# A change to a kernel

A Trainium2 kernel in raw Bass. Each change is traced through the code before it is run; then its result is given, and at the end why.

## The inputs

From the reference program:

~~~python
kernel_name = 'mk_sandwich_d2_jaxref_r8_917bb6'
~~~

The reference program's inputs, by name, type and shape:

~~~text
L0_attn_x: float32 [2, 1024, 256]
L0_attn_wq_codes: float32 [256, 2048]
L0_attn_wq_scales: float32 [8, 2048]
L0_attn_bq: float32 [2048]
L0_attn_wk_codes: float32 [256, 2048]
L0_attn_wk_scales: float32 [8, 2048]
L0_attn_bk: float32 [2048]
L0_attn_wv_codes: float32 [256, 2048]
L0_attn_wv_scales: float32 [8, 2048]
L0_attn_bv: float32 [2048]
L0_attn_wo_codes: float32 [2048, 256]
L0_attn_wo_scales: float32 [64, 256]
L0_attn_bo: float32 [256]
L0_ffn_gate_w: float32 [704, 256]
L0_ffn_up_w: float32 [704, 256]
L0_ffn_down_w: float32 [256, 704]
L0_ffn_gate_s: float32 [704]
L0_ffn_up_s: float32 [704]
L0_ffn_down_s: float32 [256]
L1_attn_w_attn: float32 [256, 768]
L1_attn_b_attn: float32 [768]
L1_attn_w_proj: float32 [256, 256]
L1_attn_b_proj: float32 [256]
L1_ffn_gate_w: float32 [16, 256]
L1_ffn_Wg: float32 [16, 256, 128]
L1_ffn_Wu: float32 [16, 256, 128]
L1_ffn_Wd: float32 [16, 128, 256]
L1_ffn_sWg: float32 [256, 256]
L1_ffn_sWu: float32 [256, 256]
L1_ffn_sWd: float32 [256, 256]
~~~

## The kernel

This version passes the check below. Parts that the changes do not touch are left out, as marked.

~~~python
from contextlib import ExitStack
import concourse.bass as bass
from concourse import mybir
F32 = mybir.dt.float32
F32R = mybir.dt.float32r
BF16 = mybir.dt.bfloat16
ALU = mybir.AluOpType
ACT = mybir.ActivationFunctionType
AX = mybir.AxisListType
P = 128
BATCH, SEQ, C = 2, 1024, 256
TOK = BATCH * SEQ
TT = TOK // P
KC = C // P
NB = 512
GT = NB // P
# ... lines 17 to 28 left out
class Count:
    def __init__(self, sem, base=0):
        self.sem, self.base, self.n = sem, base, 0
    def inc(self, ins):
        ins.then_inc(self.sem, 1)
        self.n += 1
    def wait(self, eng):
        eng.wait_ge(self.sem, self.base + self.n)
# ... lines 37 to 41 left out
class Stage:
    def __init__(self, nc, ctx, name):
        self.nc, self.ctx, self.name = nc, ctx, name
    def sb(self, n, shape, dt=F32):
        return self.ctx.enter_context(self.nc.sbuf_tensor(f"{self.name}_{n}", shape, dt))
    def halves(self, n, shape):
        return [self.sb(f"{n}_{h}", shape, F32R) for h in ("hi", "lo")]
    def sem(self, n):
        return self.ctx.enter_context(self.nc.semaphore(f"{self.name}_{n}"))
# ... lines 51 to 55 left out
def project(nc, out, stationary, moving):
    for kt in range(KC):
        ins = three_passes(nc, out, stationary(kt), moving(kt), start=kt == 0, stop=kt == KC - 1)
# ... lines 59 to 64 left out
def run_block(nc, *programs):
    with nc.Block() as block:
        @block.sync
        def _(sp):
# ... lines 69 to 71 left out
        def _(pool):
# ... lines 73 to 75 left out
        def _(pe):
# ... lines 77 to 79 left out
        def _(act):
# ... lines 81 to 83 left out
        def _(dve):
            for p in programs:
                p.vector(dve)
class Norm:
    groups = TT // GT
    sizes = dict(stats=TT * 6, mean_var=TT * 2, power=GT, veps=TT, neg_mean=TT, rstd=TT, offset=TT)
    def __init__(self, nc, ctx, k, name, *, x=None, load=False, out=None, bank=0, room, ahead=0):
        self.nc, self.k, self.x, self.load, self.out, self.bank = nc, k, x, load or x is None, out, bank
        self.ahead, self.meanwhile = ahead, nothing
        self.done = dict(gpsimd=ahead, scalar=ahead, vector=ahead)
        self.scalings = 0
        self.lag = 0 if x is None else 2
        st = Stage(nc, ctx, name)
# ... lines 97 to 104 left out
        self.loaded = [st.sem(f"loaded{g}") for g in range(self.groups if self.load else 0)]
        self.own, self.power_set, self.pool_own = (st.sem(n) for n in ("own", "power_set", "pool_own"))
        if x is not None:
            self.acc_stats, self.acc_ready, self.acc_normed = (st.sem(n) for n in ("acc_stats", "acc_ready", "acc_normed"))
        if out is None:
            self.x_stats, self.x_ready, self.x_normed = (st.sem(n) for n in ("x_stats", "x_ready", "x_normed"))
            self.turned, self.hi_done, self.lo_done = (st.sem(n) for n in ("turned", "hi_done", "lo_done"))
        else:
            self.x_final, self.stored = st.sem("x_final"), st.sem("stored")
# ... lines 114 to 121 left out
    def sync(self, sp):
        if self.load:
            for g in range(self.ahead, self.groups):
# ... lines 125 to 131 left out
    def last_groups(self):
        return range(max(self.ahead, self.groups - self.lag), self.groups)
# ... lines 134 to 141 left out
    def early_gpsimd(self, pool, g):
        if self.x is not None:
            self.scale_and_offset(pool, g, self.acc_stats, self.acc_ready)
        if g >= self.ahead + self.lag:
# ... lines 146 to 152 left out
    def gpsimd(self, pool):
        if not self.done["gpsimd"]:
            self.prepare(pool)
        for g in range(self.done["gpsimd"], self.groups):
# ... lines 157 to 170 left out
    def normalise(self, src, g, done):
# ... lines 172 to 174 left out
        ins.then_inc(done, 1)
# ... lines 176 to 189 left out
    def early_vector(self, dve, g):
        if self.x is not None:
            self.statistics(dve, self.k.acc, g, self.acc_stats)
        if g >= self.ahead + self.lag:
            self.add_up(dve, g - self.lag)
    def early_scalar(self, act, g):
# ... lines 196 to 198 left out
        if g >= self.ahead + self.lag:
# ... lines 200 to 206 left out
    def take_hi(self, act, g):
        if self.out is None:
            act.wait_ge(self.turned, g + 1)
            self.nc.scalar.activation(self.k.xT[0][:, :, g * NB:(g + 1) * NB], self.banks(g), ACT.Copy).then_inc(self.hi_done, 1)
    def take_lo(self, dve, g):
        if self.out is None:
            dve.wait_ge(self.hi_done, g + 1)
            hi, lo = (h[:, :, g * NB:(g + 1) * NB] for h in self.k.xT)
            self.nc.vector.tensor_tensor(lo, self.banks(g), hi.bitcast(F32), ALU.subtract).then_inc(self.lo_done, 1)
    def turn(self, pe, g):
# ... lines 217 to 219 left out
        for kt in range(KC):
            for j, t in enumerate(self.tiles(g)):
                ins = self.nc.tensor.transpose(self.banks(g)[:, kt, j * P:(j + 1) * P],
                                               self.k.acc[:, t, kt * P:(kt + 1) * P], self.k.ident[:])
        ins.then_inc(self.turned, 1)
    def tensor(self, pe):
        if self.out is None:
            for g in range(self.groups):
                if g and g == self.ahead:
                    self.meanwhile(pe)
                self.turn(pe, g)
    def rest_of_acc(self, dve):
        for g in range(self.done["vector"], self.groups):
            self.early_vector(dve, g)
        self.done["vector"] = self.groups
    def rest(self):
        return Program(nothing, nothing, nothing, self.rest_of_acc, nothing)
    def scalar(self, act):
        for g in range(self.ahead):
            self.take_hi(act, g)
        for g in range(self.done["scalar"], self.groups):
# ... lines 241 to 243 left out
        for g in range(self.ahead, self.groups):
            self.take_hi(act, g)
    def vector(self, dve):
        for g in range(self.ahead):
            self.take_lo(dve, g)
        for g in range(self.done["vector"], self.groups):
# ... lines 250 to 252 left out
        for g in range(self.ahead, self.groups):
            self.take_lo(dve, g)
HP = 2
WQKV = 3 * KC * HP * D0
WO = HP * C
ST = SEQ // P
QG = ST // GT
def attention0_stage(nc, k, name, ins, after):
# ... lines 261 to 263 left out
    qk_uses, v_uses = HP * 2 * SEQ // NB, ST * HP * D0 // NB
    uses = qk_uses + 2 * tiles
    passes = H0 // HP
    scale_rows = FP4_BLOCK
    with ExitStack() as ctx:
        st = Stage(nc, ctx, name)
# ... lines 270 to 276 left out
        bias_o_in, ident_in = st.sem("bias_o_in"), st.sem("ident_in")
# ... lines 278 to 282 left out
        prob = st.sb("prob", [P, 2, SEQ])
        v_whole = scales[:, 0:2 * NB].rearrange("p (a n) -> p a n", a=2)
        norm = Norm(nc, ctx, k, "norm0", room=prob[:, 0, :])
        bias_o = prob[:, 1, 0:C]
        probT = st.halves("probT", [P, 2, ST, NB])
        o = st.halves("o", [P, NB])
# ... lines 289 to 291 left out
        landed, staged_free, w_ready, wo_ready = (st.sem(n) for n in ("landed", "staged_free", "w_ready", "wo_ready"))
        ring_full, ring_hi, ring_free = (st.sem(n) for n in ("ring_full", "ring_hi", "ring_free"))
        scale_set = st.sem("scale_set")
        v_full, v_taken, v_hi_done, v_done = (st.sem(n) for n in ("v_full", "v_taken", "v_hi_done", "v_done"))
        score_full, max_ready, exp_done = (st.sem(n) for n in ("score_full", "max_ready", "exp_done"))
        o_full, o_hi_done, o_done = (st.sem(n) for n in ("o_full", "o_hi_done", "o_done"))
        out_full, out_done, own, split = (st.sem(n) for n in ("out_full", "out_done", "own", "split"))
# ... lines 299 to 306 left out
        def qk_chunk(n):
            return n // (SEQ // NB) % 2, n // (2 * SEQ // NB), n % (SEQ // NB)
        OUT_AT = (2, 4)
        NORM_ACC_DVE, NORM_ACC_ACT, NORM_X_DVE, NORM_X_ACT = (2, 4), (9, 10), (11, 12), (13, 14)
        def halves(eng, projections, attend, begin_norm=None):
            projections(0, 0, first=True)
            with eng.Fori(0, passes - 1) as m:
# ... lines 314 to 316 left out
            attend(passes - 1, 0)
            projections(passes - 1, 1)
            attend(passes - 1, 1, begin_norm)
        @block.sync
        def _(sp):
# ... lines 322 to 345 left out
            with sp.Fori(0, passes) as m:
                sp.wait_ge(staged_free, m + 1)
                load(m)
            sp.wait_ge(staged_free, passes + 1)
            for g in range(after.ahead):
# ... lines 351 to 353 left out
        def _(pool):
            pool.nop().then_inc(staged_free, 1)
# ... lines 356 to 359 left out
            for _ in range(2):
                pool.nop().then_inc(v_done, 1)
# ... lines 362 to 394 left out
            with pool.Fori(0, passes - 1) as m:
# ... lines 396 to 398 left out
                pool.nop().then_inc(staged_free, 1)
                split_weights(m + 1)
            pool.wait_ge(wo_ready, passes)
            pool.nop().then_inc(staged_free, 1)
            v_lo(passes - 1)
            after.prepare(pool)
            for g in range(after.ahead):
                after.early_gpsimd(pool, g)
            for g in range(after.ahead):
                after.scale_x(pool, g)
            after.early_gpsimd(pool, after.ahead)
            after.done["gpsimd"] = after.ahead + 1
        @block.tensor
        def _(pe):
# ... lines 413 to 415 left out
            def project_qk(half, b, some):
                for n in some:
                    which, head, c = qk_chunk(n)
                    cols = slice(head * D0, (head + 1) * D0)
                    tokens = slice(b * SEQ + c * NB, b * SEQ + (c + 1) * NB)
# ... lines 421 to 424 left out
                    project(nc, qk_bank(n), lambda kt: [h[:, which, kt, cols] for h in w],
                            lambda kt: [h[:, kt, tokens] for h in k.xT]).then_inc(ring_full, 1)
            def project_v(half, b, n):
# ... lines 428 to 431 left out
                for j in range(2):
                    t = b * ST + 2 * n + j
                    mm = project(nc, v_bank(n)[:, j * HP * D0:(j + 1) * HP * D0],
                                 lambda kt: [h[:, kt, t * P:(t + 1) * P] for h in k.xT],
                                 lambda kt: [h[:, 2, kt, :] for h in w])
                mm.then_inc(v_full, 1)
            def score(half, i):
                head, t = i // ST, i % ST
                pe.wait_ge(exp_done, half * tiles + i + 1)
                for c in range(SEQ // NB):
                    mm = three_passes(nc, scores(i)[:, c, :], [h[:, head, t * P:(t + 1) * P] for h in q],
                                      [h[:, head, c * NB:(c + 1) * NB] for h in key])
                mm.then_inc(score_full, 1)
            def turn(half, i):
                pe.wait_ge(exp_done, half * tiles + i + 3)
                for half_tile in range(2):
                    use = turn_use(i, half_tile)
                    take_ring(half, use)
                    for j in range(GT):
                        kt = half_tile * GT + j
                        mm = nc.tensor.transpose(ring(use)[:, j * P:(j + 1) * P], prob[:, i % 2, kt * P:(kt + 1) * P], k.ident[:])
                    mm.then_inc(ring_full, 1)
            def weighted_v(half, g, part):
                head = g // QG
                if part == 0:
                    pe.wait_ge(ring_free, half * uses + turn_use((g + 1) * GT - 1, 1) + 3)
                    if g == groups - 1:
                        pe.wait_ge(exp_done, half * tiles + tiles - 1 + 2)
# ... lines 460 to 464 left out
                for kt in range(part * n, (part + 1) * n):
                    mm = three_passes(nc, o_bank(g), [h[:, kt, head * D0:(head + 1) * D0] for h in v],
                                      [h[:, g % 2, kt, :] for h in probT], start=kt == 0, stop=kt == ST - 1)
                if part == GT - 1:
                    mm.then_inc(o_full, 1)
            def output(half, g, part):
# ... lines 471 to 474 left out
                for j in range(2):
                    t = part * 2 + j
                    mm = three_passes(nc, out_bank[:, j * C:(j + 1) * C], [h[:, t * P:(t + 1) * P] for h in o],
                                      [h[:, g // QG, :] for h in wo])
                mm.then_inc(out_full, 1)
# ... lines 480 to 520 left out
            for part in range(2):
                output(passes * BATCH - 1, groups - 1, part)
        @block.scalar
        def _(act):
            for _ in range(2):
                act.nop().then_inc(exp_done, 1)
            norm.scalar(act)
            def exp(half, i):
# ... lines 529 to 531 left out
                nc.scalar.activation(prob[:, i % 2, :], scores(i).rearrange("p a b -> p (a b)"), ACT.Exp,
                                     bias=neg_max[:, i % 2:i % 2 + 1],
                                     accum_out=total[:, i:i + 1]).then_inc(exp_done, 1)
            def projections(m, b, first=False):
                half = m * BATCH + b
                for n in range(qk_uses):
                    which, head, c = qk_chunk(n)
                    act.wait_ge(ring_full, half * uses + n + 1)
                    nc.scalar.activation((q, key)[which][0][:, head, c * NB:(c + 1) * NB], qk_bank(n), ACT.Identity,
# ... lines 541 to 543 left out
            def attend(m, b, beside=None):
                half = m * BATCH + b
                for i in range(tiles):
                    g, j = i // GT, i % GT
                    for half_tile in range(2):
                        use = turn_use(i, half_tile)
                        act.wait_ge(ring_full, half * uses + use + 1)
                        nc.scalar.activation(
                            probT[0][:, g % 2, half_tile * GT:(half_tile + 1) * GT, j * P:(j + 1) * P],
# ... lines 553 to 567 left out
            def begin_norm(i):
                if i in NORM_ACC_ACT:
                    after.early_scalar(act, NORM_ACC_ACT.index(i))
                if i in NORM_X_ACT:
                    after.normalise_x(act, NORM_X_ACT.index(i))
            halves(act, projections, attend, begin_norm)
            after.early_scalar(act, after.ahead)
            after.done["scalar"] = after.ahead + 1
        @block.vector
        def _(dve):
            for _ in range(2):
                dve.nop().then_inc(ring_free, 1)
            dve.nop().then_inc(o_done, 1)
            dve.nop().then_inc(out_done, 1)
# ... lines 582 to 605 left out
            def projections(m, b, first=False):
                half = m * BATCH + b
                for n in range(qk_uses):
                    if not first and n in OUT_AT:
                        add_up(half - 1, (b - 1) % BATCH, groups - 1, OUT_AT.index(n))
# ... lines 611 to 614 left out
                    to = [h[:, head, c * NB:(c + 1) * NB] for h in (q, key)[which]]
# ... lines 616 to 618 left out
            def attend(m, b, beside=None):
                half = m * BATCH + b
                for i in range(tiles):
# ... lines 622 to 624 left out
                    for half_tile in range(2):
                        use = turn_use(i, half_tile)
                        dve.wait_ge(ring_hi, half * uses + use + 1)
                        to = [h[:, g % 2, half_tile * GT:(half_tile + 1) * GT, j * P:(j + 1) * P] for h in probT]
# ... lines 629 to 646 left out
            def begin_norm(i):
                if i in NORM_ACC_DVE:
                    dve.wait_ge(out_done, (passes * BATCH - 1) * groups * 2 + 1)
                    after.early_vector(dve, NORM_ACC_DVE.index(i))
                if i in NORM_X_DVE:
                    after.add_up(dve, NORM_X_DVE.index(i))
            halves(dve, projections, attend, begin_norm)
            dve.wait_ge(out_done, passes * BATCH * groups * 2 - 1)
            after.early_vector(dve, after.ahead)
            after.done["vector"] = after.ahead + 1
            for part in range(2):
                add_up(passes * BATCH - 1, BATCH - 1, groups - 1, part)
def mlp_stage(nc, ctx, k, name, w_dram, n_chunks, before, after, *, hidden_scales=None, out_scale=None, weigh=None,
# ... lines 660 to 662 left out
    per_chunk = TOK // NB
    pair = 2 * per_chunk
    last = n_chunks // 2 - 1
    st = Stage(nc, ctx, name)
    staged = st.sb("staged", [P, 2, cols])
    w_hi, w_lo = st.halves("w", [P, 2, cols])
    gate_act = st.sb("gate_act", [P, 2, NB])
    hidden = st.sb("hidden", [P, 2, NB])
    hid_hi, hid_lo = st.halves("hid", [P, 2, NB])
    landed = [st.sem(f"landed{n}") for n in range(2)]
    staged_free, hi_split, w_ready = (st.sem(n) for n in ("staged_free", "hi_split", "w_ready"))
    gate_full, up_full, silu_done, prod_done = (st.sem(n) for n in ("gate_full", "up_full", "silu_done", "prod_done"))
    hi_done, lo_done, down_full, acc_done = (st.sem(n) for n in ("hi_done", "lo_done", "down_full", "acc_done"))
    if hidden_scales is not None:
        scales = st.sb("scales", [P, 2, n_chunks])
        gate_scale = st.sb("gate_scale", [P, 2])
        scales_in, scale_set = st.sem("scales_in"), st.sem("scale_set")
    if out_scale is not None:
        row = st.sb("row", [P, C])
        row_in, scaled = st.sem("row_in"), st.sem("scaled")
# ... lines 683 to 697 left out
    def gate_up(pe, m, s):
        e, c = s // per_chunk % 2, s % per_chunk
        step = m * pair + s
        tokens = slice(c * NB, (c + 1) * NB)
        if c == 0:
            pe.wait_ge(w_ready, m * 2 + s // per_chunk + 1)
        x = lambda kt: [h[:, kt, tokens] for h in k.xT]
        pe.wait_ge(before.lo_done, c + 1)
        pe.wait_ge(silu_done, step + 1)
        project(nc, gate_bank(s), lambda kt: [w[:, e, kt * IM:(kt + 1) * IM] for w in (w_hi, w_lo)],
                x).then_inc(gate_full, 1)
        pe.wait_ge(prod_done, step + 1)
        project(nc, up_bank(s), lambda kt: [w[:, e, cols_up + kt * IM:cols_up + (kt + 1) * IM]
# ... lines 711 to 741 left out
    def first_banks(act):
        for _ in range(2):
            act.nop().then_inc(silu_done, 1)
    def scalar(act):
# ... lines 746 to 767 left out
        after.done["scalar"] = per_chunk - 1
    def gpsimd(pool):
        for _ in range(2):
            pool.nop().then_inc(lo_done, 1)
# ... lines 772 to 783 left out
        after.done["gpsimd"] = per_chunk - 1
    def split_weights(dve, m, e):
# ... lines 786 to 795 left out
        dve.nop().then_inc(staged_free, 1)
    def first_weights(dve):
        for _ in range(2):
            dve.nop().then_inc(prod_done, 1)
        for _ in range(4):
            dve.nop().then_inc(acc_done, 1)
# ... lines 802 to 804 left out
    def vector(dve):
# ... lines 806 to 853 left out
        after.done["vector"] = per_chunk
    if early_steps:
        before.meanwhile = first_steps
    return Program(first_loads, nothing, first_banks, first_weights, nothing), Program(sync, tensor, scalar, vector, gpsimd)
def route_stage(nc, ctx, k, name, router_dram, weigh, before):
    st = Stage(nc, ctx, name)
# ... lines 860 to 866 left out
    landed, own, r_ready, logits_full, score_ready = (
        st.sem(n) for n in ("landed", "own", "r_ready", "logits_full", "score_ready"))
    def sync(sp):
        sp.dma_start(router[:], router_dram).then_inc(landed, 16)
    def logits(pe, tiles):
        for t in tiles:
            if t % GT == 0:
                pe.wait_ge(before.lo_done, t // GT + 1)
            ins = project(nc, k.psum[:, 0, t * N_EXPERT:(t + 1) * N_EXPERT],
                          lambda kt: [h[:, kt, t * P:(t + 1) * P] for h in k.xT],
                          lambda kt: [r[:, kt, :] for r in (r_hi, r_lo)])
        return ins
    ahead = before.ahead * GT
    def first_logits(pe):
        pe.wait_ge(r_ready, 1)
        logits(pe, range(ahead))
    before.meanwhile = first_logits
    def tensor(pe):
        logits(pe, range(ahead, TT)).then_inc(logits_full, 1)
# ... lines 886 to 910 left out
        link.step(dve, nc.vector.tensor_scalar(rest[:], rest[:], 0.0, None, ALU.is_lt))
        link.step(dve, nc.vector.tensor_tensor(rest[:], rest[:], score[:], ALU.mult))
        link.step(dve, nc.vector.tensor_tensor(weigh[:, N_SHARED * TT:].rearrange("p (e t) -> p t e", t=TT), rest[:],
                                               factor[:].unsqueeze(2).broadcast_to([P, TT, N_EXPERT]), ALU.mult))
    return (Program(sync, nothing, nothing, vector, nothing), Program(nothing, tensor, scalar, nothing, nothing),
            (find_best, take_best, sum_best, weigh_best))
HG = 4
HEAD_ROWS = P // HG
STACK = 64
N_SHIFT = 2 * GT
def attention1_stage(nc, k, name, ins, before, after):
    passes = H1 // HG
    chunks = SEQ // NB
    pairs = HG // 2
    half_steps = [(c, kt, h) for c in range(chunks) for kt in range((c + 1) * GT) for h in range(HG)]
    half_pieces = [(c, t, part, 2 * pair + i) for c in range(chunks) for pair in range(pairs)
                   for t in range(c * GT, (c + 1) * GT) for part in range(c + 1) for i in range(2)]
    assert len(half_steps) == len(half_pieces)
    HALF = len(half_steps)
    PASS = BATCH * HALF
    STEPS, HALVES = passes * PASS, passes * BATCH
    LEAD_SCORES, LEAD_MAX, FIRST = 3, 40, 16
    chunk_start = [half_steps.index((c, 0, 0)) for c in range(chunks)] + [HALF]
    stack_jobs = [(c, pair, which) for c in range(chunks) for pair in range(pairs) for which in range(2)]
    N_STACK = len(stack_jobs)
    PROJ_STEPS, STACK_STEPS = (0, 16), (3, 4, 7, 9, 20, 22, 35, 38)
    PROLOGUE_USES = chunks + N_STACK
    V_USES = TT * C // NB
    V_STEPS = range(2 - LEAD_MAX, 2 - LEAD_MAX + 4 * V_USES, 4)
    SCORE_BANKS, PROBS = 3, 6
    def misc_jobs(g):
        half, r = g // HALF, g % HALF
        jobs = []
        for c in range(chunks):
            of = (g + LEAD_MAX - 2) // HALF
            if (g + LEAD_MAX - 2) % HALF == chunk_start[c + 1] % HALF:
                of -= int(c == chunks - 1)
                if 0 <= of < HALVES:
                    jobs.append(("maxima", of, c))
        if g in V_STEPS:
            jobs.append(("v", 0, V_STEPS.index(g)))
        if g >= 0 and r in PROJ_STEPS and half + 1 < HALVES:
            jobs.append(("project", half + 1, PROJ_STEPS.index(r)))
# ... lines 954 to 960 stand in the diff
    first_use, uses = {}, PROLOGUE_USES
    for g in range(-LEAD_MAX, STEPS + FIRST):
        first_use[g] = uses
        uses += len(misc_jobs(g))
# ... lines 965 to 974 stand in the diff
        with eng.Fori(0, passes - 1) as m:
            for g in range(FIRST, FIRST + PASS):
                step(m, g)
        for g in range(STEPS - PASS + FIRST, STEPS + FIRST):
            step(0, g)
    with ExitStack() as ctx:
        st = Stage(nc, ctx, name)
        w_in = st.sb("w_in", [P, KC * P])
        w = st.halves("w", [P, KC, P])
        wv = st.halves("wv", [P, KC, C])
        wp = st.halves("wp", [P, passes, C])
        bias_in, bias = st.sb("bias_in", [P, 1]), st.sb("bias", [P, 1])
        to_stack = st.sb("to_stack", [P, 2 * 2 * pairs, P], F32R)
        one = st.sb("one", [P, 1])
        masks = st.sb("masks", [P, 2, P], BF16)
        ident_b = st.sb("ident_b", [P, P], BF16)
        tile_rows = st.sb("tile_rows", [P, GT, P])
        sum_rows = st.sb("sum_rows", [P, HG])
        q = [[st.sb(f"q_{b}{h}", [P, SEQ], F32R) for h in range(HG)] for b in range(BATCH)]
        key = [[st.sb(f"key_{b}{h}", [P, SEQ], F32R) for h in range(HG)] for b in range(BATCH)]
        qk = st.halves("qk", [P, chunks, NB])
        v_all = st.sb("v_all", [P, TT, C])
        v = [st.sb(f"v_{b}", [P, ST, HG, 2 * D1]) for b in range(BATCH)]
        peaks = st.sb("peaks", [P, 2, HALF])
        peak = st.sb("peak", [P, HG, GT])
        shift = st.sb("shift", [P, HG, STACK + N_SHIFT])
        probT = st.sb("probT", [P, PROBS, NB])
        o = st.sb("o", [P, chunks, NB])
        over_sum = st.sb("over_sum", [P, GT * HG])
        wide = st.sb("wide", [P, GT * HG, HEAD_ROWS])
        factor = wide[:].rearrange("p a b -> p (a b)")
        y = st.halves("y", [P, NB])
        wv_in, early = factor, probT[:].rearrange("p a b -> p (a b)")
        wp_in = early[:, 0:passes * C]
        bias_v = early[:, passes * C:(passes + 1) * C]
        bias_y = early[:, (passes + 2) * C:(passes + 3) * C]
        masks_in = early[:, (passes + 1) * C:(passes + 2) * C].rearrange("p (a b) -> p a b", b=P)
        to_stack_in = early[:, (passes + 3) * C:(passes + 3) * C + 4 * pairs * P]
        consts, landed, w_free, w_ready, split = (
            st.sem(n) for n in ("consts", "landed", "w_free", "w_ready", "split"))
        to_stack_ready = st.sem("to_stack_ready")
        prepared, zeroed, ones_set, wv_ready, wp_ready = (st.sem(n) for n in ("prepared", "zeroed", "ones_set", "wv_ready", "wp_ready"))
        max_full, max_free, peak_done, shift_ready, shifted = (
# ... lines 1018 to 1024 stand in the diff
        max_bank = lambda n: k.psum[:, n % 2, :]
        score_bank = lambda g: k.psum[:, 2 + g % SCORE_BANKS, :]
        o_bank = k.psum[:, 5, :]
        misc_bank = lambda n: k.psum[:, 6 + n % 2, :]
        stack_rows = lambda h: slice(h % 2 * STACK, (h % 2 + 1) * STACK)
        shift_rows = lambda h: slice(0, N_SHIFT) if h % 2 else slice(STACK, STACK + N_SHIFT)
        other_rows = lambda h: slice(0, STACK) if h % 2 else slice(STACK, P)
        shift_cols = lambda h: slice(STACK, STACK + N_SHIFT) if h % 2 else slice(0, STACK + N_SHIFT)
        chunk = lambda c: slice(c * NB, (c + 1) * NB)
        def wait_misc(eng, m, use):
            eng.wait_ge(misc_free[use % 2], m * (USES // 2) + use // 2 + 1)
        def wait_read(eng, m, use):
            eng.wait_ge(misc_free[use % 2], m * (USES // 2) + use // 2 + 2)
        @block.sync
        def _(sp):
            before.sync(sp)
            for to, n in ((to_stack_in, "to_stack"), (wv_in, "w_v"), (masks_in, "masks"),
                          (tile_rows[:], "tile_rows"), (sum_rows[:], "sum_rows"), (wp_in, "w_proj")):
# ... lines 1043 to 1045 left out
            with sp.Fori(0, passes) as m:
# ... lines 1047 to 1050 left out
        def _(pool):
            for _ in range(chunks):
                pool.nop().then_inc(y_ready, 1)
            pool.nop().then_inc(w_free, 1)
# ... lines 1055 to 1057 left out
            def halve(whole, parts, ready, n):
                width = whole.shape[1]
                nc.gpsimd.tensor_tensor(parts[0], whole, one[:].broadcast_to([P, width]), ALU.mult).then_inc(split, 1)
                pool.wait_ge(split, n)
                nc.gpsimd.tensor_tensor(parts[1], whole, f32(parts[0]), ALU.subtract).then_inc(ready, 1)
            def split_weights(m, at):
                pool.wait_ge(landed, (m + at + 1) * 32)
                if at:
                    pool.wait_ge(qk_lo, (m + at) * BATCH * chunks)
                nc.gpsimd.tensor_tensor(bias[:], bias_in[:], one[:], ALU.mult)
                halve(w_in[:], [flat(h[:]) for h in w], w_ready, m + at + (3 if at else 1))
                pool.wait_ge(w_ready, m + at + 1)
                pool.nop().then_inc(w_free, 1)
            def out_operand(m, half, c, use):
                at = m * BATCH * chunks * 2 + (chunks * half + c) * 2
                wait_read(pool, m, use)
                nc.gpsimd.tensor_tensor(factor, o[:, c, :], factor, ALU.mult).then_inc(y_split, 1)
                pool.wait_ge(y_split, at + 1)
                nc.gpsimd.tensor_tensor(y[0][:], factor, one[:].broadcast_to([P, NB]), ALU.mult).then_inc(y_split, 1)
# ... lines 1077 to 1082 stand in the diff
                    pool.wait_ge(weighed, m * PASS + (half - 1) * HALF + SCORE_BANKS)
                nc.gpsimd.tensor_tensor(
                    v[b][:, :, :, 0:D1],
                    v_all[:, b * ST:(b + 1) * ST, bass.ds((m + half // BATCH) * HG * D1, HG * D1)].rearrange("p t (h d) -> p t h d", d=D1),
                    one[:].unsqueeze(2).unsqueeze(3).broadcast_to([P, ST, HG, D1]), ALU.mult).then_inc(v_ready, 1)
# ... lines 1088 to 1096 stand in the diff
                        pool.wait_ge(inverted, m * BATCH * chunks + half * chunks + c + 1)
                        nc.gpsimd.tensor_tensor(wide[:], over_sum[:].unsqueeze(2).broadcast_to([P, GT * HG, HEAD_ROWS]),
                                                one[:].unsqueeze(2).broadcast_to([P, GT * HG, HEAD_ROWS]), ALU.mult).then_inc(widened, 1)
                        pool.wait_ge(widened, m * BATCH * chunks + half * chunks + c + 1)
                    if kind == "spread":
                        out_operand(m, half, c, first_use[g] + n)
                if g in NORM_ACC_POOL:
                    after.early_gpsimd(pool, NORM_ACC_POOL.index(g))
                if g in NORM_X_POOL:
                    after.scale_x(pool, NORM_X_POOL.index(g))
            before.gpsimd(pool)
            split_weights(0, 0)
            pool.wait_ge(consts, 128)
            halve(wv_in, [flat(h[:]) for h in wv], wv_ready, 2)
            halve(wp_in, [flat(h[:]) for h in wp], wp_ready, 3)
            pool.wait_ge(wp_ready, 1)
            pads = [(key[0][h], rows(h), value) for h in range(HG) for rows, value in ((other_rows, 0.0), (shift_rows, 1.0))]
            for h in range(HG):
                pads += [(q[1][h], other_rows(h), 0.0), (key[1][h], other_rows(h), 0.0), (key[1][h], shift_rows(h), 1.0)]
# ... lines 1116 to 1124 left out
        def _(pe):
            def maxima_scores(m, n):
                half, (c, t, part, h) = n // HALF, half_pieces[n % HALF]
                b = half % BATCH
                rows = stack_rows(h)
                keys = slice(part * NB, min((part + 1) * NB, (t + 1) * P))
                bank = max_bank(n)[:, 0:keys.stop - keys.start]
                if part == 0 and t % GT == 0 and h % 2 == 0:
                    pe.wait_ge(stacked, m * BATCH * N_STACK * 2 + (half * N_STACK + stack_jobs.index((c, h // 2, 1)) + 1) * 2)
                pe.wait_ge(max_free, m * PASS + n + 1)
                own = keys.stop == (t + 1) * P
                mm = nc.tensor.matmul(bank, q[b][h][rows, t * P:(t + 1) * P], key[b][h][rows, keys], start=True, stop=not own)
                if own:
                    mm = nc.tensor.matmul(bank[:, -P:], ident_b[:], masks[:, 0, :], start=False, stop=True)
                mm.then_inc(max_full, 1)
            def scores(m, g):
                half, (c, kt, h) = g // HALF, half_steps[g % HALF]
                b = half % BATCH
                q0 = max(0, kt - c * GT) * P
                if g == 0:
                    pe.wait_ge(ones_set, 1 + 2 * HG)
                if kt == 0:
# ... lines 1147 to 1155 stand in the diff
                q0 = max(0, kt - c * GT) * P
# ... lines 1157 to 1163 stand in the diff
                                     stop=kt == (c + 1) * GT - 1).then_inc(weighed, 1)
            def project_qk(m, half, c, bank):
                pe.wait_ge(w_ready, m + half // BATCH + 1)
                tokens = slice(half % BATCH * SEQ + c * NB, half % BATCH * SEQ + (c + 1) * NB)
                return project(nc, bank, lambda kt: [x[:, kt, :] for x in w], lambda kt: [x[:, kt, tokens] for x in k.xT])
            def stack(m, half, j, bank):
                c, pair, which = stack_jobs[j]
                pe.wait_ge(qk_lo, m * BATCH * chunks + half * chunks + c + 1)
                for part in range(2):
                    mm = nc.tensor.matmul(bank, to_stack[:, (which * pairs + pair) * 2 + part, :], qk[part][:, c, :],
                                          start=part == 0, stop=part == 1)
                return mm
            def shared(m, g):
                for n, (kind, half, c) in enumerate(misc_jobs(g)):
                    use = first_use[g] + n
                    misc = misc_bank(use)
                    wait_misc(pe, m, use)
                    at = half * chunks + c
                    if kind == "project":
                        mm = project_qk(m, half, c, misc)
                    elif kind == "stack":
                        mm = stack(m, half, c, misc)
                    elif kind == "v":
                        pe.wait_ge(wv_ready, 1)
                        for j in range(2):
                            t = 2 * c + j
                            mm = project(nc, misc[:, j * C:(j + 1) * C], lambda kt: [x[:, kt, t * P:(t + 1) * P] for x in k.xT],
                                         lambda kt: [x[:, kt, :] for x in wv])
                    elif kind == "maxima":
                        pe.wait_ge(shift_ready, m * BATCH * chunks + at + 1)
                        for h in range(HG):
                            cols = shift_cols(h)
                            mm = nc.tensor.transpose(misc[0:cols.stop - cols.start, h * P:(h + 1) * P], shift[:, h, cols], k.ident[:])
                    elif kind == "sums":
                        pe.wait_ge(o_done, m * BATCH * chunks + at + 2)
                        for t in range(GT):
                            mm = nc.tensor.matmul(misc[:, t * HG:(t + 1) * HG], o[:, c, t * P:(t + 1) * P], sum_rows[:],
                                                  start=True, stop=True)
                    elif kind == "spread":
                        pe.wait_ge(widened, m * BATCH * chunks + at + 1)
                        for t in range(GT):
                            mm = nc.tensor.matmul(
# ... lines 1206 to 1208 left out
                    else:
                        pe.wait_ge(y_ready, m * BATCH * chunks + at + 1 + chunks)
                        for j in range(2):
                            t = 2 * int(kind == "out1") + j
                            mm = three_passes(nc, misc[:, j * C:(j + 1) * C], [x[:, t * P:(t + 1) * P] for x in y],
                                              [x[:, bass.ds(m + half // BATCH, 1), :].squeeze(1) for x in wp])
                    mm.then_inc(misc_full, 1)
            def step(m, g):
                if 0 <= g + LEAD_SCORES < STEPS:
                    scores(m, g + LEAD_SCORES)
                if g + LEAD_MAX < STEPS:
                    maxima_scores(m, g + LEAD_MAX)
                shared(m, g)
                if 0 <= g < STEPS and g % HG == HG - 1:
# ... lines 1223 to 1226 left out
            for use in range(PROLOGUE_USES):
                wait_misc(pe, 0, use)
                if use < chunks:
                    project_qk(0, 0, use, misc_bank(use)).then_inc(misc_full, 1)
                else:
                    stack(0, 0, use - chunks, misc_bank(use)).then_inc(misc_full, 1)
# ... lines 1233 to 1236 left out
        def _(act):
            for _ in range(SCORE_BANKS):
                act.nop().then_inc(exp_done, 1)
            act.nop().then_inc(o_done, 1)
# ... lines 1241 to 1243 left out
            def take_stack(m, half, j, use):
# ... lines 1245 to 1251 left out
                act.nop().then_inc(misc_free[use % 2], 1)
            def exp(m, g):
                c, kt, _ = half_steps[g % HALF]
                q0 = max(0, kt - c * GT) * P
                act.wait_ge(weighed, m * PASS + g + 1)
                act.wait_ge(scores_full, m * PASS + g + 1)
                nc.scalar.activation(probT[:, g % PROBS, q0:], score_bank(g)[:, q0:], ACT.Exp,
                                     scale=float(D1) ** -0.5).then_inc(exp_done, 1)
            def copy_o(m, half, c):
                act.wait_ge(y_ready, m * BATCH * chunks + half * chunks + c + 1)
                act.wait_ge(weighed, m * PASS + half * HALF + chunk_start[c + 1] + PROBS)
                nc.scalar.activation(o[:, c, :], o_bank, ACT.Copy).then_inc(o_done, 1)
            def step(m, g):
                half, r = g // HALF, g % HALF
                if 0 <= g + LEAD_SCORES < STEPS:
                    exp(m, g + LEAD_SCORES)
                if 0 <= g < STEPS and r == chunk_start[1]:
# ... lines 1269 to 1271 left out
                for n, (kind, of, j) in enumerate(misc_jobs(g)):
                    use = first_use[g] + n
# ... lines 1274 to 1277 left out
                    if kind == "spread":
                        act.wait_ge(misc_full, m * USES + use + 1)
                        nc.scalar.activation(factor, misc_bank(use), ACT.Copy).then_inc(misc_free[use % 2], 1)
                if g in NORM_ACC_ACT:
                    after.early_scalar(act, NORM_ACC_ACT.index(g))
                if g in NORM_X_ACT:
                    after.normalise_x(act, NORM_X_ACT.index(g))
            for _ in range(PROBS):
                act.nop().then_inc(weighed, 1)
            before.scalar(act)
            for h in range(HG):
                rows = other_rows(h)
                zeros = q[0][h][rows].rearrange("p (t n) -> p t n", n=P)
                done = nc.scalar.activation(zeros, k.ident[rows].unsqueeze(1).broadcast_to(list(zeros.shape)), ACT.Copy,
                                            scale=0.0)
            done.then_inc(zeroed, 1)
            act.wait_ge(w_ready, 1)
            for use in range(PROLOGUE_USES):
                if use < chunks:
                    take_projection(0, 0, use, use)
                else:
                    take_stack(0, 0, use - chunks, use)
            timeline(act, step)
        @block.vector
        def _(dve):
            for _ in range(2):
                dve.nop().then_inc(max_free, 1)
            for n in range(2):
                dve.nop().then_inc(misc_free[n], 1)
            def take_max(m, n):
                half, (c, t, part, h) = n // HALF, half_pieces[n % HALF]
                width = min(NB, (t + 1) * P - part * NB)
                dve.wait_ge(max_full, m * PASS + n + 1)
                nc.vector.tensor_reduce(peaks[:, half % 2, n % HALF:n % HALF + 1], max_bank(n)[:, 0:width], AX.X, ALU.max,
                                        negate=True).then_inc(max_free, 1)
                if n % HALF + 1 in chunk_start:
                    take_shift(m, half, c, n)
            def take_shift(m, half, c, n):
# ... lines 1316 to 1319 left out
                dve.wait_ge(max_free, m * PASS + n + 3)
                if c == 0:
                    nc.vector.tensor_copy(by_head(peak[:]), of_chunk[:, :, :, :, 0]).then_inc(peak_done, 1)
                else:
                    for pair in range(pairs):
                        done = nc.vector.tensor_tensor(peak[:, 2 * pair:2 * pair + 2, :], of_chunk[:, pair, :, :, 0],
                                                       of_chunk[:, pair, :, :, 1], ALU.min)
                    done.then_inc(peak_done, 1)
                base = m * BATCH * chunks * 2 + (half * chunks + c) * 2
                dve.wait_ge(peak_done, base + 1)
                nc.vector.tensor_copy(hi.bitcast(F32R), peak[:]).then_inc(peak_done, 1)
                dve.wait_ge(peak_done, base + 2)
                nc.vector.tensor_tensor(lo, peak[:], hi, ALU.subtract).then_inc(shift_ready, 1)
            def take_lo(m, half, c, use):
                n = m * BATCH * chunks + half * chunks + c + 1
# ... lines 1335 to 1338 left out
                dve.nop().then_inc(misc_free[use % 2], 1)
            def place_maxima(m, g, h):
                for n, (kind, half, c) in enumerate(misc_jobs(g)):
                    if kind == "maxima":
                        use, rows = first_use[g] + n, shift_rows(h)
# ... lines 1344 to 1348 left out
                        if h == HG - 1:
                            dve.wait_ge(shifted, m * BATCH * chunks * HG + (half * chunks + c + 1) * HG)
                            dve.nop().then_inc(misc_free[use % 2], 1)
            def shared(m, g):
                for h in range(HG):
                    if g - h >= -LEAD_MAX:
                        place_maxima(m, g - h, h)
                for n, (kind, half, c) in enumerate(misc_jobs(g)):
                    use = first_use[g] + n
                    misc = misc_bank(use)
                    if kind in ("spread", "stack"):
# ... lines 1360 to 1362 left out
                        continue
                    if kind == "maxima":
                        continue
                    dve.wait_ge(misc_full, m * USES + use + 1)
                    b, at = half % BATCH, half * chunks + c
                    if kind == "v":
                        nc.vector.tensor_tensor(
                            v_all[:, 2 * c:2 * c + 2, :], misc.rearrange("p (t n) -> p t n", t=2),
                            bias_v.unsqueeze(1).broadcast_to([P, 2, C]), ALU.add).then_inc(misc_free[use % 2], 1)
                    elif kind == "sums":
                        nc.vector.reciprocal(over_sum[:], misc[:, 0:GT * HG]).then_inc(inverted, 1)
                        dve.wait_ge(inverted, m * BATCH * chunks + at + 1)
                        dve.nop().then_inc(misc_free[use % 2], 1)
                    else:
                        t = b * ST + c * GT + 2 * int(kind == "out1")
                        nc.vector.tensor_tensor(k.acc[:, t:t + 2, :], k.acc[:, t:t + 2, :],
                                                misc.rearrange("p (t n) -> p t n", n=C), ALU.add).then_inc(misc_free[use % 2], 1)
            def step(m, g):
                if g + LEAD_MAX < STEPS:
# ... lines 1382 to 1388 stand in the diff
            before.rest_of_acc(dve)
            before.vector(dve)
            dve.wait_ge(consts, 128)
            nc.vector.tensor_copy(to_stack[:].rearrange("p a b -> p (a b)"), to_stack_in).then_inc(to_stack_ready, 1)
            nc.vector.tensor_copy(masks[:], masks_in)
            nc.vector.tensor_copy(ident_b[:], k.ident[:]).then_inc(prepared, 1)
            nc.vector.memset(shift[:], 0.0)
            dve.wait_ge(zeroed, 1)
            for c in range(chunks):
                take_lo(0, 0, c, c)
            nc.vector.tensor_copy(k.acc[:], bias_y.unsqueeze(1).broadcast_to([P, TT, C]))
            for b in range(BATCH):
                nc.vector.memset(v[b][:, :, :, D1:], 1.0)
            timeline(dve, step)
def build(nc, ins, out):
    with ExitStack() as ctx:
        k = Core()
        def sb(n, s, d=F32):
            return ctx.enter_context(nc.sbuf_tensor(n, s, d))
# ... lines 1408 to 1411 left out
        k.psum = ctx.enter_context(nc.psum_tensor("psum", [P, 8, NB], F32))
        k.x = sb("x_sb", [P, TT, C])
        half = TT // GT // BATCH
        room = sb("room_sb", [P, sum(Norm.sizes.values())])[:]
        norm1 = Norm(nc, ctx, k, "norm1", x=k.x, room=room, load=True, bank=4, ahead=half)
        norm2 = Norm(nc, ctx, k, "norm2", x=k.x, room=room)
        norm3 = Norm(nc, ctx, k, "norm3", x=k.x, room=room, bank=4, ahead=half)
# ... lines 1419 to 1431 left out
def kernel(**inputs):
# ... lines 1433 to 1438 left out
    def chunks(gate, up, down):
# ... lines 1440 to 1449 left out
    arrays["ffn0_w"] = chunks(*(pad_hidden(given[f"L0_ffn_{n}_w"]).T for n in ("gate", "up")),
# ... lines 1451 to 1454 left out
    passes = H1 // HG
    qk = w_attn[:, :2 * C].reshape(KC, P, 2, passes, HG * D1)
    arrays["w_attn"] = qk.transpose(3, 1, 0, 2, 4).reshape(passes, P, KC * P)
    arrays["b_qk"] = b_attn[:2 * C].reshape(2, passes, HG * D1).transpose(1, 0, 2).reshape(passes, P, 1)
# ... lines 1459 to 1466 left out
    arrays["moe_w"] = np.concatenate([
        chunks(given["L1_ffn_sWg"], given["L1_ffn_sWu"], given["L1_ffn_sWd"]),
        chunks(side_by_side(given["L1_ffn_Wg"]), side_by_side(given["L1_ffn_Wu"]),
# ... lines 1470 to 1472 left out
    arrays["masks"] = np.stack([np.triu(later, 1), np.tril(later, -1)], axis=1)
    arrays["to_stack"] = np.zeros((P, 2, HG // 2, 2, P), np.float32)
    for which, parts in enumerate(((0, 1, 0), (0, 0, 1))):
# ... lines 1476 to 1492 left out
~~~

## The check

Each version is built for the chip and then run in the instruction-level simulator with its race detector on. The run must end, and the outputs must be finite and agree with the reference within bounds. A version can fail by a data race, a semaphore race, a deadlock, NaN or inf, wrong values, a read of memory that it has not written, or a refusal by the build. The simulator fills memory that was never written with NaN and refuses most reads of bytes that still belong to an earlier tile.

## Change 1, to the kernel above

~~~diff
--- before.py
+++ after.py
@@ -954,7 +954,7 @@
         if g >= 0 and r in STACK_STEPS and half + 1 < HALVES:
             jobs.append(("stack", half + 1, STACK_STEPS.index(r)))
         for at, kind, back, c in ((18, "sums", 0, 0), (23, "spread", 0, 0), (31, "out0", 0, 0), (33, "out1", 0, 0),
-                                  (2, "sums", 1, 1), (5, "spread", 1, 1), (14, "out0", 1, 1), (15, "out1", 1, 1)):
+                                  (11, "sums", 1, 1), (15, "spread", 1, 1), (21, "out0", 1, 1), (22, "out1", 1, 1)):
             if r == at and 0 <= half - back < HALVES:
                 jobs.append((kind, half - back, c))
         return jobs
@@ -965,10 +965,11 @@
     v_use = [first_use[g] + misc_jobs(g).index(("v", 0, n)) for n, g in enumerate(V_STEPS)]
     USES = first_use[FIRST + PASS] - first_use[FIRST]
     assert USES % 2 == 0
+    OUT1 = 22
     LAST = STEPS - HALF
-    NORM_ACC_DVE, NORM_X_DVE = (LAST + 17, LAST + 19), (LAST + 27, LAST + 29)
-    NORM_ACC_POOL, NORM_X_POOL = (LAST + 19, LAST + 21), (LAST + 29, LAST + 31)
-    NORM_ACC_ACT, NORM_X_ACT = (LAST + 21, LAST + 24), (LAST + 49, LAST + 51)
+    NORM_ACC_DVE, NORM_X_DVE = (LAST + 24, LAST + 26), (LAST + 34, LAST + 36)
+    NORM_ACC_POOL, NORM_X_POOL = (LAST + 26, LAST + 28), (LAST + 36, LAST + 38)
+    NORM_ACC_ACT, NORM_X_ACT = (LAST + 28, LAST + 31), (LAST + 49, LAST + 51)
     def timeline(eng, step):
         for g in range(-LEAD_MAX, FIRST):
             step(0, g)
@@ -1018,7 +1019,8 @@
             st.sem(n) for n in ("max_full", "max_free", "peak_done", "shift_ready", "shifted"))
         misc_full, qk_hi, qk_lo, stacked = (st.sem(n) for n in ("misc_full", "qk_hi", "qk_lo", "stacked"))
         misc_free = [st.sem(f"misc_free{n}") for n in range(2)]
-        scores_full, exp_done, weighed = (st.sem(n) for n in ("scores_full", "exp_done", "weighed"))
+        scores_full, exp_done, cleared, weighed = (
+            st.sem(n) for n in ("scores_full", "exp_done", "cleared", "weighed"))
         v_ready, inverted, widened = (st.sem(n) for n in ("v_ready", "inverted", "widened"))
         o_done, y_split, y_ready = (st.sem(n) for n in ("o_done", "y_split", "y_ready"))
         block = ctx.enter_context(nc.Block())
@@ -1077,6 +1079,16 @@
                 pool.wait_ge(y_split, at + 2)
                 nc.gpsimd.tensor_tensor(y[1][:], factor, f32(y[0][:]), ALU.subtract).then_inc(y_ready, 1)
                 pool.wait_ge(y_ready, m * BATCH * chunks + chunks * half + c + 1 + chunks)
+            def clear(m, g):
+                c, kt, _ = half_steps[g % HALF]
+                if kt < c * GT:
+                    pool.nop().then_inc(cleared, 1)
+                else:
+                    q0 = (kt - c * GT) * P
+                    prob = probT[:, g % PROBS, q0:q0 + P]
+                    pool.wait_ge(exp_done, m * PASS + g + 1 + SCORE_BANKS)
+                    nc.gpsimd.affine_select(out=prob, in_=prob, pattern=[[1, P]], compare_op=ALU.is_ge, fill=0.0, base=0,
+                                            channel_multiplier=-1).then_inc(cleared, 1)
             def take_v(m, half):
                 b = half % BATCH
                 if half > 1:
@@ -1088,9 +1100,11 @@
                 pool.wait_ge(v_ready, m * BATCH + half + 1)
             def step(m, g):
                 half, r = g // HALF, g % HALF
-                if g >= 0 and r == 8 and half + 1 < HALVES:
+                if 0 <= g + LEAD_SCORES < STEPS:
+                    clear(m, g + LEAD_SCORES)
+                if g >= 0 and r == 20 and half + 1 < HALVES:
                     take_v(m, half + 1)
-                if g >= 0 and half % BATCH == 0 and r == 30 and half // BATCH + 1 < passes:
+                if g >= 0 and half % BATCH == 0 and r == 27 and half // BATCH + 1 < passes:
                     split_weights(m, half // BATCH + 1)
                 for n, (kind, half, c) in enumerate(misc_jobs(g)):
                     if kind == "sums":
@@ -1147,9 +1161,7 @@
                     pe.wait_ge(shifted, m * BATCH * chunks * HG + (half * chunks + c) * HG + h + 1)
                 pe.wait_ge(exp_done, m * PASS + g + 1)
                 mm = nc.tensor.matmul(score_bank(g)[:, q0:], key[b][h][:, kt * P:(kt + 1) * P],
-                                      q[b][h][:, c * NB + q0:(c + 1) * NB], start=True, stop=kt < c * GT)
-                if kt >= c * GT:
-                    mm = nc.tensor.matmul(score_bank(g)[:, q0:q0 + P], ident_b[:], masks[:, 1, :], start=False, stop=True)
+                                      q[b][h][:, c * NB + q0:(c + 1) * NB], start=True, stop=True)
                 mm.then_inc(scores_full, 1)
             def weigh_v(m, g):
                 half, (c, kt, _) = g // HALF, half_steps[g % HALF]
@@ -1157,7 +1169,8 @@
                 if kt == 0:
                     pe.wait_ge(o_done, m * BATCH * chunks + half * chunks + c + 1)
                     pe.wait_ge(v_ready, m * BATCH + half + 1)
-                pe.wait_ge(exp_done, m * PASS + g + 1 + SCORE_BANKS)
+                done, ahead = (cleared, 0) if kt >= c * GT else (exp_done, SCORE_BANKS)
+                pe.wait_ge(done, m * PASS + g + 1 + ahead)
                 for h in range(HG):
                     nc.tensor.matmul(o_bank[h * HEAD_ROWS:(h + 1) * HEAD_ROWS, q0:], v[half % BATCH][:, kt, h, :],
                                      probT[:, (g - HG + 1 + h) % PROBS, q0:], start=kt == 0,
@@ -1382,7 +1395,7 @@
                     take_max(m, g + LEAD_MAX)
                 shared(m, g)
                 if g in NORM_ACC_DVE:
-                    wait_read(dve, m, first_use[LAST + 15] + misc_jobs(LAST + 15).index(("out1", HALVES - 2, chunks - 1)))
+                    wait_read(dve, m, first_use[LAST + OUT1] + misc_jobs(LAST + OUT1).index(("out1", HALVES - 2, chunks - 1)))
                     after.early_vector(dve, NORM_ACC_DVE.index(g))
                 if g in NORM_X_DVE:
                     after.add_up(dve, NORM_X_DVE.index(g))
~~~

### Trace

1. Hunks in order.
 - `misc_jobs`: the four `back`=1 jobs move from r = 2, 5, 14, 15 to r = 11, 15, 21, 22. This touches `misc_bank`, `misc_full`, `misc_free` and `first_use`.
 - `OUT1 = 22`, and the NORM step tuples for vector and pool, and `NORM_ACC_ACT` for scalar, move later.
 - A new semaphore `cleared`.
 - Pool gains `clear`: a nop or an `affine_select` on `probT[:, g % PROBS, q0:q0+P]`.
 - Pool `step` calls `clear(m, g + 3)`; `take_v` moves to r = 20 and `split_weights` to r = 27.
 - `scores` loses its mask matmul on `score_bank(g)`.
 - `weigh_v` waits on `cleared` for diagonal tiles.
 - The vector's norm wait uses `LAST + OUT1`.

2. Constants. GT = 4, chunks = 2, HG = 4. `half_steps` has 16 entries for c = 0 and 32 for c = 1, so HALF = 48 and PASS = 96. With `w` of P columns holding both q and k for one pass, HG*D1 = 64, and C = 256 gives passes = 4. Hence STEPS = 384, HALVES = 8, LAST = 336.

3. The moved jobs and the loop. `timeline` runs g = -40..15 once, then `for g in range(FIRST, FIRST + PASS)` inside `eng.Fori(0, passes - 1)`, which is g = 16..111 for m = 0, 1, 2, then `range(STEPS - PASS + FIRST, STEPS + FIRST)`, which is g = 304..399 with m = 0. `FIRST` stays 16, since `LEAD_SCORES, LEAD_MAX, FIRST = 3, 40, 16` is not in the diff. Is the job list of g = 16..111 still valid for the later trips? The guard is `if r == at and 0 <= half - back < HALVES`. The old `back` jobs all had r ≤ 15, so half 0 with `half - back` = -1 fell before the loop body, and the body saw them at half 1 and at g = 96..111. The new sums (r = 11) and spread (r = 15) still satisfy that: g = 107 and 111 are inside. The new out0 and out1 at r = 21, 22 do not. At g = 21 and 22 half is 0, `half - back` = -1, and no job is made. Their partners for half 1 would be g = 117 and 118, outside the body. This is followed next.

4. Counting uses. A full half has 2 maxima, 2 project, 8 stack, 4 jobs for c = 0 and 4 for c = 1, which is 20, so 40 per pass. The window 16..111 has 40 - 2 = 38, since the two out jobs of half -1 are absent. `USES = first_use[FIRST + PASS] - first_use[FIRST]` = 38, and `assert USES % 2 == 0` holds. But `first_use` is filled by walking every g to STEPS + FIRST. In window 112..207, g = 117 and 118 do have half - back = 1, so it counts 40; window 208..303 also counts 40. With F = first_use[16], first_use[304] = F + 38 + 40 + 40 = F + 118. The three loop trips really execute 3 * 38 = 114 uses.

5. What the epilogue then waits for. The tensor engine's step(0, 304) has half 6 and r = 16, and 16 is in `PROJ_STEPS`, so a project job for half 7 exists with use = F + 118. Before it comes `wait_misc(pe, m, use)`: `misc_free[use % 2]` ≥ (F + 118)//2 + 1. The supply on each parity is one initial nop plus one increment per executed use of that parity. Within the loop, `m * (USES // 2)` matches the executed count, so the trips themselves run. After them uses 0..F+113 exist, giving (F + 114)//2 + 1 for a matching parity. The threshold exceeds that by 2. The waiting use is itself the next one to be issued, and `misc_free` is only raised by readers of issued uses. So nothing can raise it.

6. Could another engine rescue it? The scalar reader of that use waits `misc_full` ≥ use + 1 = F + 119, while F + 114 were issued; it waits too, and so does the vector reader behind it. Pool's later waits depend on those. The tensor engine stays stopped at g = 304. The lost out0 and out1 for halves 1 and 3 would also leave `k.acc` incomplete, but the run never reaches an output.

7. Do the loop trips stop earlier? y for half 1, c = 1 is written at g = 111, and the next spread overwrites it without a reader; Pool's `wait_read` uses the spread's own use, so no wait is missing there. `copy_o` waits `y_ready`, which Pool still raises. The `y_ready` threshold for out jobs is at most what Pool has produced. The trips proceed.

8. `clear`. Arithmetic first: keep where column - partition ≥ 0, which is query ≥ key in this key-by-query tile, so the fill zeroes the masked triangle. `probT` is F32 in SBUF, so Pool reaches it. `wait_ge(exp_done, m*PASS + g + 1 + SCORE_BANKS)` means exp g is complete. One increment per g gives `cleared` = g + 1.

9. Are the nop increments ordered behind the selects? Selects are g = 0..15, nops 16..31, selects 32..47. `weigh_v` at g = 15 waits `cleared` ≥ 16. Pool's step 12 issues select 15, step 13 issues nop 16 with no wait between. The Trainium skill's PSUM page says a nop is a sequencer instruction that waits only for earlier dispatch, so nop 16 can supply the sixteenth count while select 15 still writes slot 15 % 6 = 3. That is a possible semaphore race, open on some schedules. The code elsewhere places waits before such nops, as in `pool.wait_ge(w_ready, m + at + 1)`. From nops to selects, as at g = 35 with threshold 36, the order is safe.

10. `take_v` at r = 20 follows the sums job at r = 11, whose `inverted` wait implies half - 1 finished reading `v[b]`; this keeps the old order. `split_weights` at r = 27 needs 4 increments of `qk_lo` per pass, the last from the project job at r = 16; reachable. The norm steps after LAST + 22 follow batch 0's last out1, as `wait_read` states.

11. `scores` with `stop=True` alone: the unmasked lower triangle goes through exp and is then overwritten with 0.0; no later reader takes it unmasked if the order holds.

12. Weighing. The use-count mismatch of 4 at g = 304 holds on every schedule and stops all engines. The nop ordering of `cleared` is a possible race met earlier in time, dependent on how nops are counted. The certain fault ranks first: the forecast is a hang on `misc_free` at the epilogue's first job, with a semaphore race as the runner-up.

Verdict before the run: it deadlocks (chance of passing: 4 in 100).

### Result

The version failed with a semaphore race.

~~~text
SemaphoreRace: PE (I-7729) waits for semaphore $226 attn1_cleared >= 16, which can be met by Pool (I-6646) (incremented it to 13), Pool (I-6648) (incremented it to 14), Pool (I-6650) (incremented it to 15), Pool (I-6652) (incremented it to 16) and also by Pool (I-6653) (incremented it to 17), Pool (I-6654) (incremented it to 18), Pool (I-6655) (incremented it to 19), Pool (I-6660) (incremented it to 20), Pool (I-6661) (incremented it to 21), Pool (I-6662) (incremented it to 22): on hardware the wait may pass after either.
~~~

## Trying a fix

Step 9 found this: Pool's selects raise attn1_cleared to 13 through 16; nops I-6653 to I-6655 and I-6660 to I-6662 raise it to 17 through 22, unordered against PE's wait for 16. Order the nops. Steps 3 to 5 found a second fault: FIRST must exceed OUT1, 22.

~~~diff
--- before.py
+++ after.py
@@ -930,5 +930,5 @@
     PASS = BATCH * HALF
     STEPS, HALVES = passes * PASS, passes * BATCH
-    LEAD_SCORES, LEAD_MAX, FIRST = 3, 40, 16
+    LEAD_SCORES, LEAD_MAX, FIRST = 3, 40, 23
     chunk_start = [half_steps.index((c, 0, 0)) for c in range(chunks)] + [HALF]
     stack_jobs = [(c, pair, which) for c in range(chunks) for pair in range(pairs) for which in range(2)]
@@ -1083,4 +1083,5 @@
                 c, kt, _ = half_steps[g % HALF]
                 if kt < c * GT:
+                    pool.wait_ge(cleared, m * PASS + g)
                     pool.nop().then_inc(cleared, 1)
                 else:
~~~

Each nop now follows all earlier selects. With FIRST = 23 the body g = 23..118 holds g = 117 and 118, so USES is 40 on every trip, and the last g, 406, reaches the final out1. take_v(0, 1) moves to the prologue, while take_v(m, 3) in the body has its weighed wait. The risk is an unprinted line that assumes 16, or exp of unmasked scores overflowing; both seem less likely than a pass. Chance of passing: 85 in 100.

The patched version passed the check.

The pass confirms that the two hunks together suffice; the patched version was not run on a chip. The wait cures the race. It is needed only at the first nop of each half, where g % HALF is 16; at the other fifteen it adds nothing. No printed part of the change is given up. The deadlock never showed in a run, so the `FIRST` hunk, not tested alone, rests on its arithmetic.

## Why change 1 failed

The deciding rule is the Trainium skill's, on its PSUM page: a nop's increment is no completion signal for the engine instruction before it. Before the change `weigh_v` waited only on `exp_done` for its probabilities. Its bare nops all came ahead of the first `activation`, so none could stand in for one. By that rule a chip could be harmed too: the tensor engine could read unmasked probabilities from `probT` (not run).

The trace in hindsight. Step 9 found the cause. Step 12 went wrong: "a possible race met earlier in time, dependent on how nops are counted", ranked below the hang. It treated the race as a matter of schedule, but the check reports a wait that different increments can meet where no order is proved. That wait falls in the prologue, at g = 15, whereas the hang needs three loop trips and g = 304. Step 9's own numbers put it first.

The hang's arithmetic in steps 3 to 5 holds, though the failing run ended earlier and could not show it. The patched version lacks the shortfall: with `FIRST` at 23 the body's window is 23..118, and every window counts 40 uses.

To carry over. When a change raises one semaphore from both engine instructions and bare nops, check, for every wait that a nop's increment could meet too early, that the nop is ordered either behind the wait itself or behind the completions that the wait counts. Rank such an unordered pair by where its wait first stands, ahead of a hang that comes only trips later.
